# Two routed expert feed-forward layers around latent attention with rotary position embedding

A Trainium2 kernel in Tile, and a series of changes to it. Each change is traced through the code, then its result is given.

The kernel runs a routed expert layer, a latent attention layer and a second routed expert layer over B batches, with residual sums kept in the DRAM tiles `acc_d`. In each expert layer, rows are normed into `xn_d`, listed per expert in a table (filled by one-hot matmuls or by scatters through `tab_d`), gathered by index, multiplied on TensorE and added back by indirect DMA. The attention loop walks over (batch, head) items: `put_scores` runs ahead of the transposes and weighted sums, and query tiles are made two head pairs ahead. Side work is written as generators, which the lists `beside` and `asked` advance one part at a time between pieces of the main loop. Pools with a fixed number of slots per tag bound what is live, and the order in which the code writes accesses decides which access depends on which.

## The inputs

The reference program's inputs, by name, type and shape:

~~~text
L0_attn_hidden_states: float32 [4, 512, 256]
L0_attn_wq_a: float32 [256, 64]
L0_attn_q_a_norm_w: float32 [64]
L0_attn_wq_b: float32 [64, 2048]
L0_attn_wkv_a: float32 [256, 128]
L0_attn_kv_a_norm_w: float32 [64]
L0_attn_wkv_b: float32 [64, 2048]
L0_attn_wo: float32 [1024, 256]
L0_ffn_gate_kernel: float32 [256, 8]
L0_ffn_w0_kernel: float32 [8, 256, 512]
L0_ffn_w1_kernel: float32 [8, 256, 512]
L0_ffn_wo_kernel: float32 [8, 512, 256]
~~~

## The kernel

This version passes the check below. Parts that the changes do not touch are left out, as marked.

~~~python
import math
from contextlib import ExitStack
import concourse.bass as bass
import concourse.tile as tile
from concourse import mybir
from concourse.masks import make_identity, make_upper_triangular
from concourse._compat import with_exitstack
F32 = mybir.dt.float32
I32 = mybir.dt.int32
AF = mybir.ActivationFunctionType
ALU = mybir.AluOpType
AX = mybir.AxisListType
PSUM = bass.MemoryType.PSUM
P = 128
NH = 16
NOPE = 64
ROPE = 64
HALF = ROPE // 2
VDIM = 64
RANK = 64
QHEAD = NOPE + ROPE
LN_EPS = 1e-5
RMS_EPS = 1e-6
BIG = 3.0e38
LEAD = 1
@with_exitstack
def kernel_body(
    ctx: ExitStack,
    tc: tile.TileContext,
    x: bass.AP,
    wq_a: bass.AP,
    q_norm_w: bass.AP,
    wq_b: bass.AP,
    wkv_a: bass.AP,
    kv_norm_w: bass.AP,
# ... lines 36 to 44 left out
):
    nc = tc.nc
    B, S, D = x.shape
    NE, _, MLP = w0_k.shape
    NT = S // P
    DC = D // P
    MC = MLP // P
    NPAIR = NH // 2
    scale = QHEAD ** -0.5
    NG = B * NT
    NTOK = B * S
    WE = DC * MLP
    assert WE == MC * D
    NHI = P // NE
    NTILES = (2 * NTOK + (P - 1) * NE) // P
    def n_full(m):
        return -(-(2 * m * S - (P - 1) * NE) // P)
    const = ctx.enter_context(tc.tile_pool(name="const", bufs=1))
    wpool = ctx.enter_context(tc.tile_pool(name="weights", bufs=1))
    xpool = ctx.enter_context(tc.tile_pool(name="x", bufs=2))
    small = ctx.enter_context(tc.tile_pool(name="small", bufs=3))
    rt = ctx.enter_context(tc.tile_pool(name="route", bufs=1))
    bp = ctx.enter_context(tc.tile_pool(name="batch", bufs=2))
    tp = ctx.enter_context(tc.tile_pool(name="turned", bufs=1))
    tm = ctx.enter_context(tc.tile_pool(name="tmp", bufs=2))
    xp = ctx.enter_context(tc.tile_pool(name="xn", bufs=2))
    sp = ctx.enter_context(tc.tile_pool(name="scratch", bufs=1))
    qp = ctx.enter_context(tc.tile_pool(name="q", bufs=4))
    pp = ctx.enter_context(tc.tile_pool(name="p", bufs=2 * NT + LEAD))
    ptp = ctx.enter_context(tc.tile_pool(name="pt", bufs=2 * NT))
    ap = ctx.enter_context(tc.tile_pool(name="o", bufs=2))
    dp = ctx.enter_context(tc.tile_pool(name="dram", bufs=1, space=bass.MemoryType.DRAM))
    ps_a = ctx.enter_context(tc.tile_pool(name="ps_a", bufs=3, space=PSUM))
    ps_t = ctx.enter_context(tc.tile_pool(name="ps_t", bufs=2, space=PSUM))
    ps_p = ctx.enter_context(tc.tile_pool(name="ps_p", bufs=3, space=PSUM))
    xn_d = [dp.tile([NTOK + P, D], F32, name=f"xn_d{f}") for f in range(2)]
    acc_d = [dp.tile([NTOK + P, D], F32, name=f"acc_d{f}") for f in range(2)]
    tab_d = [dp.tile([P * P, 2], F32, name=f"tab_d{f}") for f in range(2)]
    mark_d = dp.tile([P, n_full(2)], F32, name="mark_d")
    def rows(t, b):
        return t[b * S : (b + 1) * S, :].rearrange("(t p) d -> p t d", p=P)
    xs = {}
    def load_x(b, src):
        xs[b] = xpool.tile([P, NT, D], F32, tag="x", name="x")
        nc.sync.dma_start(xs[b], src)
    ctx.enter_context(tc.manual_schedule(engines=None))
    def x_in(b):
        return x[b].rearrange("(t p) d -> p t d", p=P)
    for b in range(2):
        load_x(b, x_in(b))
    gate_sb = wpool.tile([P, DC, 32], F32, name="gate_sb")
    nc.vector.memset(gate_sb, 0.0)
    nc.scalar.dma_start(gate_sb[:, :, :NE], gate_k.rearrange("(c p) e -> p c e", p=P))
    w_sb = [wpool.tile([P, NE * WE], F32, name=f"w{i}_sb") for i in range(3)]
    def load_expert_weights(i):
        rows_of = (w0_k, w1_k, wo_k)[i].rearrange("e k m -> (e k) m")
        width = rows_of.shape[1]
        n = P * (2 * WE // width)
        for r in range(0, rows_of.shape[0], n):
            c0 = r // P * width
            nc.sync.dma_start(
                w_sb[i][:, c0 : c0 + 2 * WE].rearrange("p (k m) -> p k m", m=width),
                rows_of[r : r + n, :].rearrange("(k p) m -> p k m", p=P),
            )
    ident = const.tile([P, P], F32, name="ident")
    make_identity(nc, ident)
    eps_ln = const.tile([P, 1], F32, name="eps_ln")
    nc.vector.memset(eps_ln, LN_EPS)
    eps_rms = const.tile([P, 1], F32, name="eps_rms")
    nc.vector.memset(eps_rms, RMS_EPS)
    def counted(name, shape, pattern, base, mult, dt=F32):
        t = const.tile(shape, dt, name=name)
        nc.gpsimd.iota(
            t, pattern=pattern, base=base, channel_multiplier=mult,
            allow_small_or_imprecise_dtypes=True,
        )
        return t
# ... lines 122 to 126 left out
    ones = const.tile([P, P], F32, name="ones")
    nc.gpsimd.memset(ones, 1.0)
    below = const.tile([P, P], F32, name="below")
    make_upper_triangular(nc, below, 1.0, diag=False)
    c_i = counted("c_i", [P, 1], [[0, 1]], 0, 1, I32)
    h_i = const.tile([P, 1], I32, name="h_i")
    nc.vector.tensor_single_scalar(h_i, c_i, NHI - 1, ALU.bitwise_and)
    e_i = const.tile([P, 1], I32, name="e_i")
    nc.vector.tensor_single_scalar(e_i, c_i, NHI.bit_length() - 1, ALU.arith_shift_right)
    starts = const.tile([P, 1], F32, name="starts")
    nc.vector.tensor_scalar_mul(starts, h_i, float(P))
    ends = const.tile([P, 1], F32, name="ends")
    nc.vector.tensor_scalar_add(ends, starts, float(P))
    e_off = const.tile([P, 1], F32, name="e_off")
    nc.vector.tensor_scalar_mul(e_off, e_i, float(WE))
    key = const.tile([P, 1], F32, name="key")
    e_f = const.tile([P, 1], F32, name="e_f")
    nc.vector.tensor_copy(e_f, e_i)
    nc.vector.scalar_tensor_tensor(key, starts, NE / P, e_f, ALU.mult, ALU.add)
    before = counted("before", [P, NE, NHI], [[1, NE], [NE, NHI]], 0, 0)
    before = before.rearrange("p e h -> p (e h)")
    nc.vector.tensor_scalar(before, before, key, None, ALU.is_gt)
    zero = tm.tile([P, D], F32, tag="tmp", name="zero")
    nc.gpsimd.memset(zero, 0.0)
    def clear():
        for t in (xn_d[0], acc_d[0], xn_d[1], acc_d[1]):
            nc.gpsimd.dma_start(t[NTOK:, :], zero)
        for t in tab_d:
            nc.gpsimd.dma_start(t.rearrange("(c s) v -> c (s v)", s=P), zero)
    wqc = wpool.tile([P, DC, 2 * RANK], F32, name="wqc")
    wkpe = wpool.tile([P, DC, 2, ROPE], F32, name="wkpe")
    wne = wpool.tile([P, NPAIR, 2, RANK], F32, name="wne")
    wvo = wpool.tile([P, NPAIR, D], F32, name="wvo")
    nwq = const.tile([P, 1], F32, name="nwq")
    nwk = const.tile([P, 1], F32, name="nwk")
    cos_sb = const.tile([P, S], F32, name="cos_sb")
    sin_sb = const.tile([P, S], F32, name="sin_sb")
    kv_src = wkv_b.rearrange("r (h d) -> r h d", d=NOPE + VDIM)
    def load_folded():
        n = NH // 2
        st = []
        for half in range(2):
            heads = slice(half * n, (half + 1) * n)
            qk = ptp.tile([P, n, NOPE], F32, tag="pt", name="qk_st")
# ... lines 171 to 174 left out
            v = ap.tile([RANK, n, VDIM], F32, tag="o", name="v_st")
            nc.sync.dma_start(v, kv_src[:, heads, NOPE:])
            st.append({"qk": qk, "v": v})
        nc.sync.dma_start(wvo, wo_attn.rearrange("(c p) d -> p c d", p=P))
        for r0 in (0, RANK):
# ... lines 180 to 198 left out
    def fold_pieces(half, st):
        n = NPAIR // 2
        g0 = half * n
        def turn(s, r0, name):
            pt = ps_a.tile([P, n, RANK], F32, tag="a", name="pt_w")
            for g in range(n):
                nc.tensor.transpose(
                    pt[:, g, :],
                    s[r0 : r0 + RANK, 2 * g : 2 * g + 2, :].rearrange("r h d -> r (h d)"),
                    ident[r0 : r0 + RANK, r0 : r0 + RANK],
                )
            t = qp.tile([P, n, RANK], F32, tag="q", name=name)
            nc.scalar.copy(t, pt)
            return t
        def turn_qk():
            st["qkT"] = [turn(st["qk"], i * RANK, f"qkT{i}") for i in range(2)]
        def fold_q():
            pa = [ps_a.tile([RANK, n, RANK], F32, tag="a", name=f"pa{j}") for j in range(2)]
# ... lines 217 to 228 left out
        def turn_v():
            st["vT"] = turn(st["v"], 0, "vT")
        def fold_o(i0):
            pb = [ps_a.tile([P, 2, D], F32, tag="a", name=f"pb{j}") for j in range(2)]
# ... lines 233 to 246 left out
    class Beside:
        def __init__(self):
            self.todo = []
        def add(self, *parts):
            self.todo.extend(parts)
        def step(self, n=1):
            for _ in range(n):
                if self.todo and next(self.todo[0], self) is self:
                    self.todo.pop(0)
        def finish(self):
            while self.todo:
                self.step()
    H2 = NT // 2
    def stats(mv, xt, t):
        sb = small.tile([P, 6], F32, tag="st", name="st")
        nc.vector.bn_stats(sb, xt[:, t, :])
        nc.vector.bn_aggr(mv[:, t, :], sb)
    def inv_sqrt(y, x, n):
# ... lines 265 to 270 left out
        a = small.tile([P, n], F32, tag="newton", name="newton")
# ... lines 272 to 277 left out
    def minus_mean(mv, rstd):
        less = small.tile([P, NT], F32, tag="less", name="less")
        nc.vector.scalar_tensor_tensor(less, mv[:, :, 0], -1.0, rstd, ALU.mult, ALU.mult)
        return less
    def norm_rows(xn, b, half, mv, rstd, less):
        for i in range(H2):
            t = half * H2 + i
# ... lines 285 to 289 left out
            else:
# ... lines 291 to 293 left out
                )
    def store_rows(queue, f, b, half, xn):
        r0 = b * S + half * H2 * P
        queue.dma_start(
            xn_d[f][r0 : r0 + H2 * P, :].rearrange("(t p) d -> p t d", p=P), xn
        )
    def turn_rows(pt, xn):
        for c in range(DC):
            for t in range(H2):
                nc.tensor.transpose(
                    pt[:, c, t * P : (t + 1) * P], xn[:, t, c * P : (c + 1) * P], ident
                )
    def normed(b, s, store=None, then=None):
        mv = small.tile([P, NT, 2], F32, tag="mv", name="mv")
# ... lines 308 to 310 left out
        var = small.tile([P, NT], F32, tag="var", name="var")
        nc.vector.tensor_scalar_add(var, mv[:, :, 1], LN_EPS)
        rstd = small.tile([P, NT], F32, tag="rstd", name="rstd")
# ... lines 314 to 316 left out
        xn = [xp.tile([P, H2, D], F32, tag="xn", name="xn") for _ in range(2)]
# ... lines 318 to 326 left out
        s["xnT"] = tp.tile([P, DC, S], F32, tag="xnT", name="xnT")
        for half in range(2):
            yield
            pt = ps_p.tile([P, DC, H2 * P], F32, tag="p", name="pt_ln")
# ... lines 331 to 338 left out
    class Phase:
        def __init__(self, f):
            self.f = f
            self.run = rt.tile([P, NE], F32, name=f"run{f}")
            nc.gpsimd.memset(self.run, 0.0)
            self.tab = rt.tile([P, 2, P], F32, tag="tab", name="tab")
            self.filled = False
            self.in_a = None
            self.between = rt.tile([P, 1], F32, tag="between", name="between")
            self.written = []
        def scatter(self, s, k, t):
            nc.gpsimd.memset(self.between, 0.0)
            put = nc.gpsimd.indirect_dma_start(
                out=tab_d[self.f],
                out_offset=bass.IndirectOffsetOnAxis(ap=s["s_i"][:, k, t : t + 1], axis=0),
                in_=s["pair"][:, k, t, :],
                in_offset=None,
            )
            for other in self.written:
                tc.declare_no_dep(put.ins, other.ins, reason="other slots")
            self.written.append(put)
        def read(self):
            t = xp.tile([P, P, 2], F32, tag="xn", name="tabr")
            get = nc.sync.dma_start(t, tab_d[self.f].rearrange("(c s) v -> c s v", s=P))
            for put in self.written:
                tc.add_manual_dep(
                    get.ins, put.ins.name,
                    mybir.DependencyInfo(
                        mybir.DependencyClass.Sync, mybir.DependencyReason.DATA
                    ),
                    reason="reads every slot",
                )
            self.written.clear()
            return t
        def take(self, t, keep):
            for i in range(2):
                if keep:
                    nc.vector.tensor_add(self.tab[:, i], self.tab[:, i], t[:, :, i])
                else:
                    nc.vector.tensor_copy(self.tab[:, i], t[:, :, i])
    def slices(pool, tag):
        at = [S, None]
        def cut(name, shape, dt=F32):
            n = math.prod(shape[1:])
            if at[0] + n > S:
                at[:] = 0, pool.tile([P, S], F32, tag=tag, name="cut")
# ... lines 385 to 394 left out
    def gate(pl, xnT):
        for c in range(DC):
            for t in range(NT):
                nc.tensor.matmul(
                    pl[32 * t : 32 * (t + 1), :],
                    lhsT=gate_sb[:, c, :],
                    rhs=xnT(t)[:, c, :],
                    start=(c == 0),
                    stop=(c == DC - 1),
                )
    def choose(ph, s, lTs, b, cut):
        nt = NT * len(lTs)
        def bcast(v):
            return v.unsqueeze(2).to_broadcast([P, nt, NE])
        pg = ps_p.tile([P, nt, 32], F32, tag="p", name="pg")
# ... lines 410 to 448 left out
        pr = ps_p.tile([P, nt, NE], F32, tag="p", name="pr")
# ... lines 450 to 485 left out
    def one_hot(oh, s, k, t, engines):
        hi, lo = (s[v][:, k, t : t + 1] for v in ("hi", "lo"))
        if engines[0] is nc.scalar:
            nc.scalar.activation(oh[:, 0, :], iota, AF.Square, bias=hi, scale=-1.0)
            nc.scalar.activation(oh[:, 0, :], oh[:, 0, :], AF.Relu, bias=1.0, scale=-1.0)
        else:
            engines[0].tensor_scalar(oh[:, 0, :], iota, hi, 1.0, ALU.is_equal, ALU.mult)
        for m in range(2):
            engines[1 + m].tensor_scalar(
                oh[:, 1 + m, :], iota, lo, s["pair"][:, k, t, m : m + 1],
                ALU.is_equal, ALU.mult,
            )
    def put(pt, oh, first, last):
        nc.tensor.matmul(
            pt.rearrange("p i l -> p (i l)"),
            lhsT=oh[:, 0, :],
            rhs=oh[:, 1:, :].rearrange("p i l -> p (i l)"),
            start=first,
            stop=last,
        )
    def route_first(ph):
        s = {}
        V, A, G = nc.vector, nc.scalar, nc.gpsimd
        mv, rstd, less, xn, xnT = {}, {}, {}, {}, {}
        def dev(b):
            rstd[b] = small.tile([P, NT], F32, tag="rstd", name="rstd")
            nc.scalar.activation(rstd[b], mv[b][:, :, 1], AF.Sqrt, bias=eps_ln)
        def rows_of(b):
            nc.vector.reciprocal(rstd[b], rstd[b])
            less[b] = minus_mean(mv[b], rstd[b])
            for half in range(2):
                xn[b, half] = ptp.tile([P, H2, D], F32, tag="pt", name="xn")
                norm_rows(xn[b, half], b, half, mv[b], rstd[b], less[b] if half else None)
                store_rows(nc.gpsimd, ph.f, b, half, xn[b, half])
        def turned(b, half, eng):
            pt = ps_a.tile([P, DC, H2 * P], F32, tag="a", name="pt_ln")
            turn_rows(pt, xn[b, half])
            xnT[b, half] = pp.tile([P, DC, H2 * P], F32, tag="p", name="xnT")
            if eng is A:
                nc.scalar.copy(xnT[b, half], pt)
            else:
                nc.vector.tensor_copy(xnT[b, half], pt)
        lT = pp.tile([P, 2, P], F32, tag="p", name="lT")
        def gated(b):
            pl = ps_p.tile([P, P], F32, tag="p", name="pl")
            gate(pl, lambda t: xnT[b, t // H2][:, :, t % H2 * P : (t % H2 + 1) * P])
            nc.scalar.copy(lT[:, b, :], pl)
        for b in range(2):
            mv[b] = small.tile([P, NT, 2], F32, tag="mv", name="mv")
# ... lines 535 to 554 left out
        for f in (
            lambda: None, fold[0][0], lambda: None, fold[0][1], lambda: None, lambda: None,
            lambda: next(listed), lambda: next(listed),
        ):
            f()
            next(parts, None)
        fold[1][0]()
        next(listed)
# ... lines 563 to 569 left out
        pt = ps_a.tile([P, 2, P], F32, tag="a", name="ptab")
        of = [(A, V, V), (V, V, V), (A, V, V), (G, V, G)]
        for j in range(2 * nt):
            oh = pp.tile([P, 3, P], F32, tag="p", name="oh")
# ... lines 574 to 579 left out
    def route_second(ph):
        s = {}
        lTs = []
        for b in range(2, B):
            yield from normed(b, s, ph.f)
            yield
            pl = ps_p.tile([P, P], F32, tag="p", name="pl")
            gate(pl, lambda t: s["xnT"][:, :, t * P : (t + 1) * P])
            lTs.append(ap.tile([P, P], F32, tag="o", name="lT"))
            nc.scalar.copy(lTs[-1], pl)
            yield
        nt = NT * len(lTs)
        yield
        yield from choose(ph, s, lTs, 2, slices(qp, "q"))
        n = nt // 2
        for t in range(0, n, 2):
            for k in range(2):
                for i in range(2):
                    ph.scatter(s, k, t + i)
                    oh = ap.tile([P, 3, P], F32, tag="o", name="oh")
                    one_hot(oh, s, k, n + t + i, [nc.vector] * 3)
                    if i == 0:
                        yield
                        pt = ps_p.tile([P, 2, P], F32, tag="p", name="ptab")
                    else:
                        yield
                    put(pt, oh, i == 0, i == 1)
                yield
                nc.vector.tensor_add(ph.tab, ph.tab, pt)
    def route_one(ph, b, then=None):
        s = {}
        yield from normed(b, s, ph.f, then)
        yield
        pl = ps_p.tile([P, P], F32, tag="p", name="pl")
        gate(pl, lambda t: s["xnT"][:, :, t * P : (t + 1) * P])
        yield
        lT = xp.tile([P, P], F32, tag="xn", name="lT")
        nc.scalar.copy(lT, pl)
        yield
        yield from choose(ph, s, [lT], b, slices(sp, "cut"))
        for k in range(2):
            for t in range(NT):
                ph.scatter(s, k, t)
                yield
    def list_tiles(ph, n, m, split=0, read=None):
        last = m == B
        res = {"rows": NTOK + P if last else m * S}
        def flags(name, n=1):
            return [rt.tile([P, 1], F32, name=f"{name}{i}{ph.f}{last}") for i in range(n)]
        def parts():
            if read is not None:
                back = ph.read()
                if read:
                    yield
                    yield
                    yield
            wide = sp.tile([P, NE, NHI], F32, tag="cut", name="wide")
            nc.vector.tensor_copy(wide, ph.run.unsqueeze(2).to_broadcast([P, NE, NHI]))
            yield
            pn = ps_p.tile([P, 1], F32, tag="p", name="pn_c")
            nc.tensor.matmul(
                pn, lhsT=wide.rearrange("p e h -> p (e h)"), rhs=ones[:, :1],
                start=True, stop=True,
            )
            yield
            if not last:
# ... lines 646 to 648 left out
                nc.vector.tensor_tensor(ph.begun, pn, starts, ALU.is_gt)
            else:
                any_, first, rest = flags("take", 3)
                nc.vector.tensor_tensor(any_, pn, starts, ALU.is_gt)
                if split:
                    nc.vector.tensor_tensor(rest, pn, ends, ALU.is_ge)
                    nc.vector.tensor_sub(first, any_, rest)
                    nc.vector.tensor_sub(rest, rest, ph.in_a)
                else:
                    nc.vector.tensor_sub(first, ph.begun, ph.in_a)
                    nc.vector.tensor_sub(rest, any_, ph.begun)
                take = [first, rest]
            yield
            po = ps_p.tile([P, 2], F32, tag="p", name="po_c")
            nc.tensor.matmul(po[:, :1], lhsT=before, rhs=take[0], start=True, stop=True)
            if last:
                nc.tensor.matmul(po[:, 1:], lhsT=ones, rhs=take[0], start=True, stop=False)
                nc.tensor.matmul(po[:, 1:], lhsT=before, rhs=take[1], start=False, stop=True)
            yield
            pos = small.tile([P, 2], F32, tag="pos", name="pos")
            nc.vector.tensor_copy(pos[:, : len(take)], po[:, : len(take)])
            sel2 = rt.tile([P, 2, NTILES], F32, tag=f"sel{last}", name="sel")
            for i, t in enumerate(take):
# ... lines 672 to 674 left out
            if last:
                nc.vector.tensor_add(sel2[:, 0, :n], sel2[:, 0, :n], sel2[:, 1, :n])
            else:
                (ph.in_a,) = flags("in_a")
                nc.vector.tensor_scalar(
                    ph.in_a, pos[:, :1], float(n), take[0], ALU.is_lt, ALU.mult
                )
            if split:
                nc.vector.tensor_scalar_mul(
                    sel2[:, 1, split:n], sel2[:, 0, split:n], float(NTOK)
                )
            if read is not None:
                yield
                ph.take(back, read)
            yield
            sel = sel2[:, 0, :n]
            px = ps_p.tile([P, 3, NTILES], F32, tag="p", name="px")
            n1 = split if split else n
            res["idx"] = rt.tile([P, NTILES], I32, tag=f"idx{last}", name="idx")
            nc.tensor.matmul(
                px[:, 0, :n1], lhsT=ph.tab[:, 0, :], rhs=sel[:, :n1], start=True, stop=True
            )
            if split:
                more = sel2[:, 1, n1:n]
                nc.tensor.matmul(
                    px[:, 0, n1:n], lhsT=ph.tab[:, 0, :], rhs=sel[:, n1:],
                    start=True, stop=False,
                )
                nc.tensor.matmul(px[:, 0, n1:n], lhsT=ones, rhs=more, start=False, stop=True)
            nc.tensor.matmul(
                px[:, 1, :n], lhsT=ph.tab[:, 1, :], rhs=sel, start=True, stop=True
            )
            nc.tensor.matmul(px[:1, 2, :n], lhsT=e_off, rhs=sel, start=True, stop=True)
            yield
            nc.vector.tensor_scalar(res["idx"][:, :n1], px[:, 0, :n1], spare, None, ALU.add)
            if split:
                nc.vector.tensor_scalar(
                    res["idx"][:, n1:n], px[:, 0, n1:n], spare, float(-NTOK),
                    ALU.add, ALU.add,
                )
            res["w"] = rt.tile([P, NTILES], F32, tag=f"wt{last}", name="wt")
            nc.vector.tensor_copy(res["w"][:, :n], px[:, 1, :n])
            res["off"] = rt.tile([1, NTILES], I32, tag=f"off{last}", name="off")
            nc.vector.tensor_copy(res["off"][:, :n], px[:1, 2, :n])
        return res, parts()
    HELD = 2
    flat_out = out.rearrange("b s d -> (b s) d")
    def ffn_tiles(f, jobs, final=None):
        n = len(jobs)
        xg, xT = {}, {}
        def gather(j):
            if j >= n:
                return
            res, i = jobs[j]
            xg[j] = ptp.tile([P, D], F32, tag="pt", name="xg")
            nc.gpsimd.indirect_dma_start(
                out=xg[j],
                out_offset=None,
                in_=xn_d[f][: res["rows"], :],
                in_offset=bass.IndirectOffsetOnAxis(ap=res["idx"][:, i : i + 1], axis=0),
            )
        def turn(j):
            if j >= n:
                return
            pt = ps_t.tile([P, DC, P], F32, tag="t", name="pt_x")
            for c in range(DC):
                nc.tensor.transpose(pt[:, c, :], xg[j][:, c * P : (c + 1) * P], ident)
            del xg[j]
            xT[j] = ptp.tile([P, DC, P], F32, tag="pt", name="xT")
            nc.vector.tensor_copy(xT[j], pt)
        def hidden(j):
# ... lines 746 to 754 left out
            for w in range(2):
                p = ps_a.tile([P, MLP], F32, tag="a", name=f"h{w}")
                for c in range(DC):
# ... lines 758 to 763 left out
                    )
                ph.append(p)
            del xT[j]
            g = pp.tile([P, MLP], F32, tag="p", name="g")
            nc.scalar.activation(g, ph[0], AF.Silu)
            it = pp.tile([P, MLP], F32, tag="p", name="it")
            nc.vector.tensor_mul(it, g, ph[1])
            return off, it
        def turn_hidden(it):
            pt = ps_t.tile([P, MC, P], F32, tag="t", name="pt_i")
            for m in range(MC):
                nc.tensor.transpose(pt[:, m, :], it[:, m * P : (m + 1) * P], ident)
            iT = pp.tile([P, MC, P], F32, tag="p", name="iT")
            nc.scalar.copy(iT, pt)
            return iT
        def project(j, off, iT):
            res, i = jobs[j]
            py = ps_p.tile([P, D], F32, tag="p", name="py")
            for m in range(MC):
# ... lines 783 to 788 left out
                )
            direct = final is not None and j >= final
            y_pool, y_tag = (ptp, "pt") if direct else (pp, "p")
            y = y_pool.tile([P, D], F32, tag=y_tag, name="yo")
            nc.vector.tensor_scalar_mul(y, py, res["w"][:, i : i + 1])
            dst = flat_out if direct else acc_d[f][: res["rows"], :]
            held.append((dst, res["idx"][:, i : i + 1], y))
            if not direct or j >= final + HELD:
                for dst, idx, y in held:
                    nc.gpsimd.indirect_dma_start(
                        out=dst,
                        out_offset=bass.IndirectOffsetOnAxis(ap=idx, axis=0),
                        in_=y,
                        in_offset=None,
                        compute_op=ALU.add,
                    )
                held.clear()
            if final is not None and j == final - 1:
                for r in range(0, NTOK, NTOK // 4):
                    r = slice(r, r + NTOK // 4)
                    nc.sync.dma_start(
                        flat_out[r, :].rearrange("(p r) d -> p (r d)", p=P),
                        acc_d[f][r, :].rearrange("(p r) d -> p (r d)", p=P),
                    )
        held = []
# ... lines 814 to 817 left out
        yield -1
        todo = None
        for j in range(n):
            gather(j + 2)
# ... lines 822 to 824 left out
            yield j
            if todo is not None:
                project(*todo)
            yield j
# ... lines 829 to 832 left out
    def rope(lo, hi, src, pool, tag):
        tcos = pool.tile([P, S], F32, tag=tag, name="tcos")
        nc.vector.tensor_mul(tcos, src, cos_sb)
        yield
        tsin = pool.tile([P, S], F32, tag=tag, name="tsin")
        nc.vector.stream_shuffle(tsin, src, swap)
        yield
        nc.gpsimd.tensor_mul(tsin, tsin, sin_sb)
        yield
        nc.gpsimd.tensor_add(hi, tcos[ROPE:], tsin[ROPE:])
        yield
        nc.gpsimd.tensor_add(lo, tcos[:ROPE], tsin[:ROPE])
    st = {}
    def prepare(b):
        s = st.setdefault(b, {})
        yield from normed(b, s)
        yield
        pk = ps_p.tile([P, S], F32, tag="p", name="pk")
        for c in range(DC):
            nc.tensor.matmul(
                pk,
# ... lines 854 to 858 left out
        s["k"] = [bp.tile([P, S], F32, tag=f"k{j}", name=f"k{j}") for j in range(2)]
        yield
        yield from rope(s["k"][1][:ROPE], s["k"][0][ROPE:], pk, xp, "xn")
        yield
        pj = ps_p.tile([P, NT, 2, RANK], F32, tag="p", name="pj")
        for t in range(NT):
            for c in range(DC):
                nc.tensor.matmul(
                    pj[:, t].rearrange("p j r -> p (j r)"),
                    lhsT=s["xnT"][:, c, t * P : (t + 1) * P],
                    rhs=wqc[:, c, :],
                    start=(c == 0),
                    stop=(c == DC - 1),
                )
        yield
        sq = xp.tile([P, NT, 2, RANK], F32, tag="xn", name="sq")
        nc.scalar.activation(sq, pj, AF.Square)
        yield
        rr = small.tile([P, NT * 2], F32, tag="rr", name="rr")
        nc.vector.tensor_reduce(
            rr, sq.rearrange("p t j r -> p (t j) r"), AX.X, ALU.add
        )
        ms = small.tile([P, NT * 2], F32, tag="ms", name="ms")
        nc.vector.tensor_scalar(ms, rr, 1.0 / RANK, RMS_EPS, ALU.mult, ALU.add)
        yield
        yield from inv_sqrt(rr, ms, NT * 2)
        yield
        low = bp.tile([P, NT, 3, RANK], F32, tag="low", name="low")
# ... lines 887 to 892 left out
        yield
        nc.gpsimd.tensor_copy(low[:, :, 2, :], low[:, :, 0, :])
        s["low"] = low
        s["q"] = bp.tile([P, S], F32, tag="lq", name="lq")
        for i in range(2):
            yield
            pt = ps_p.tile([P, S], F32, tag="p", name="plow")
# ... lines 900 to 906 left out
            a, c = slice(0, RANK), slice(RANK, P)
            hq, hk = (a, c) if i == 0 else (c, a)
            nc.vector.tensor_scalar_mul(s["q"][hq], pt[hq], nwq[hq])
            nc.vector.tensor_scalar_mul(s["k"][1 - i][hk], pt[hk], nwk[hk])
        s["ready"] = True
    def queries(b, g, qs):
        assert "ready" in st[b]
        lq = st[b]["q"]
        pn = ps_p.tile([P, S], F32, tag="p", name="pn")
        pe = ps_p.tile([P, S], F32, tag="p", name="pe")
        w = wne[:, g].rearrange("p j r -> p (j r)")
        for ps, h in ((pe, slice(RANK, P)), (pn, slice(0, RANK))):
            nc.tensor.matmul(ps, lhsT=w[h], rhs=lq[h], start=True, stop=True)
        qs.extend(qp.tile([P, S], F32, tag="q", name=f"q{j}") for j in range(2))
        yield
        turning = rope(qs[1][:ROPE], qs[0][ROPE:], pe, tm, "tmp")
        for j in range(2):
            next(turning)
            r = slice(j * RANK, (j + 1) * RANK)
            nc.scalar.copy(qs[j][r], pn[r])
            yield
        yield from turning
    def scores(b, h, t, qT):
        ps = ps_a.tile([P, S], F32, tag="a", name="ps")
        nc.tensor.matmul(
            ps,
            lhsT=qT[:, t * P : (t + 1) * P],
            rhs=st[b]["k"][h % 2],
            start=True,
            stop=True,
        )
        nm = small.tile([P, 1], F32, tag="nm", name="nm")
        nc.vector.tensor_reduce(nm, ps, AX.X, ALU.max, negate=True)
        pr = pp.tile([P, S], F32, tag="p", name="pr")
        sm = small.tile([P, 1], F32, tag="sm", name="sm")
        nc.scalar.activation(pr, ps, AF.Exp, bias=nm, accum_out=sm)
        return pr, sm
    def divide(pr, sm):
        nc.vector.reciprocal(sm, sm)
        nc.gpsimd.tensor_scalar(pr, pr, sm, 1.0, ALU.mult, ALU.mult)
    def turn_probs(probs, kc):
        pt = ps_t.tile([P, S], F32, tag="t", name="pt")
        for t in range(NT):
            nc.tensor.transpose(
                pt[:, t * P : (t + 1) * P], probs[t][:, kc * P : (kc + 1) * P], ident
            )
        s = ptp.tile([P, S], F32, tag="pt", name="pT")
        if kc % 2 == 0:
            nc.vector.tensor_copy(s, pt)
        else:
            nc.scalar.copy(s, pt)
        return s
    def weigh(b, kc, pts, po):
        for j in range(2):
            nc.tensor.matmul(
                po[j * RANK : (j + 1) * RANK],
                lhsT=st[b]["low"][:, kc, 1, :],
                rhs=pts[j],
                start=(kc == 0),
                stop=(kc == NT - 1),
            )
    def out_project(b, g0, oTs, half):
        po = ps_p.tile([P, 2, D], F32, tag="p", name="pwo")
        for j in range(2):
            t = 2 * half + j
            for i, oT in enumerate(oTs):
                nc.tensor.matmul(
# ... lines 974 to 976 left out
                    start=(i == 0),
                    stop=(i == len(oTs) - 1),
                )
        def add():
            xh = xs[b][:, 2 * half : 2 * half + 2, :]
            nc.vector.tensor_add(xh, po, xh)
        return add
    items = [(b, h) for b in range(B) for h in range(NH)]
    n_items = len(items)
    qs, probs, pts, oTs, sums = {}, {}, {}, [], {}
    o_ps = None
    def put_queries(p):
        if p < n_items // 2:
            b, h = items[2 * p]
            qs[p] = []
            yield from queries(b, h // 2, qs[p])
    def put_scores(k):
        i, t = divmod(k, NT)
        if i < n_items:
            b, h = items[i]
            pr, sums[k] = scores(b, h, t, qs[i // 2][h % 2])
            probs.setdefault(i, []).append(pr)
    def put_divide(k):
        i, t = divmod(k, NT)
        if i < n_items:
            divide(probs[i][t], sums.pop(k))
    def put_weigh(i, kcs):
        nonlocal o_ps
        b, h = items[i]
        if kcs[0] == 0:
            o_ps = ps_a.tile([P, S], F32, tag="a", name="po")
        for kc in kcs:
            weigh(b, kc, [pts.pop((i - 1, kc)), pts.pop((i, kc))], o_ps)
        if kcs[-1] == NT - 1:
            oT = ap.tile([P, S], F32, tag="o", name="oT")
            nc.scalar.copy(oT, o_ps)
            oTs.append(oT)
    def put_out(i, half):
        b, h = items[i]
        add = out_project(b, h // 2 - 1, oTs, half)
        if half == 1:
            oTs.clear()
        return add
    def finish_x(i):
        b, h = items[i]
        if h == NH - 1:
            nc.sync.dma_start(rows(acc_d[1], b), xs[b])
    folded = load_folded()
    for i in range(2):
        load_expert_weights(i)
    one, two = Phase(0), Phase(1)
    fold = [fold_pieces(half, folded[half]) for half in range(2)]
    list_a = route_first(one)
    for b in range(2, B):
        load_x(b, x_in(b))
    load_expert_weights(2)
    beside = Beside()
    n_a = n_full(2)
    list_b, listing = list_tiles(one, NTILES - n_a, B, read=True)
    jobs = [(list_a, i) for i in range(n_a)]
    jobs += [(list_b, i) for i in range(NTILES - n_a)]
# ... lines 1038 to 1043 left out
    nc.sync.dma_start(
        acc_d[0][:NTOK, :].rearrange("(p r) d -> p (r d)", p=P),
        x.rearrange("b s d -> (b s) d").rearrange("(p r) d -> p (r d)", p=P),
    )
    load_attention()
    next(tiles)
    beside.add(route_second(one), listing)
    done = (2 * 2 * S + (P - 1) * NE) // P
    place = 0
    for j in tiles:
        place = place + 1 if place < 4 else 1
        if j < n_a - 2:
            beside.step(3 if j < 2 else 2)
            if j == n_a - 3 and place == 4:
                beside.finish()
        elif j == done + 1 and place == 1:
            load_x(0, rows(acc_d[0], 0))
        elif j == done + 2 and place == 1:
            load_x(1, rows(acc_d[0], 1))
            beside.add(prepare(0), put_queries(0), put_queries(1))
        elif j > done + 3:
            beside.step()
    beside.finish()
    n_a = n_full(B - 1)
    list_a, listing = list_tiles(two, n_a, B - 1, read=False)
    jobs = [(list_a, i) for i in range(n_a)]
    list_b, listing_b = list_tiles(two, NTILES - n_a, B, NE, read=False)
    jobs += [(list_b, i) for i in range(NTILES - n_a)]
    tiles = ffn_tiles(1, jobs, n_a + NE)
    for k in range(NT + LEAD):
        put_scores(k)
        put_divide(k)
    asked = Beside()
    late = []
    for i, (b, h) in enumerate(items):
        if h == 1:
            if b > 0:
                load = None
                if b + 1 < B:
                    load = lambda b=b: load_x(b + 1, rows(acc_d[0], b + 1))
                beside.add(route_one(two, b - 1, load))
            if b == B - 1:
                beside.add(listing)
            if b + 1 < B:
                beside.add(prepare(b + 1))
        for kc in range(NT):
            at = NT * (h % 2) + kc
            k = (i + 1) * NT + LEAD + kc
            put_scores(k)
            pts[i, kc] = turn_probs(probs[i], kc)
            for f in late:
                f()
            late.clear()
            if at == 1 and i > 0:
                put_weigh(i - 1, (2, 3))
            elif at == 7:
                put_weigh(i, (0, 1))
            elif at == 3 and h % 4 == 0 and i > 1:
                late.append(put_out(i - 1, 0))
            elif at == 4 and h % 4 == 1 and i > 1:
                late.append(put_out(i - 2, 1))
                late.append(lambda i=i: finish_x(i - 2))
            elif at == 5:
                asked.add(put_queries((i + 3) // 2))
            if kc % 2:
                beside.step()
            else:
                asked.step()
            put_divide(k)
            if kc % 2:
                asked.step()
                if at in (1, 7):
                    beside.step()
            else:
                beside.step()
        probs.pop(i)
    beside.finish()
    next(tiles)
    put_weigh(n_items - 1, (2, 3))
# ... lines 1123 to 1125 left out
    next(tiles)
    beside.add(route_one(two, B - 1), listing_b)
    for j in tiles:
        if j < n_a - 2:
            beside.step()
        elif j == n_a - 2:
            beside.finish()
def _rope_tables(seq):
    import numpy as np
    base, factor, fast, slow, orig, mscale = 10000.0, 40.0, 32.0, 1.0, 512, 0.707
    exponents = np.arange(0, ROPE, 2, dtype=np.float64) / ROPE
    extra = 1.0 / base**exponents
    inter = 1.0 / (factor * base**exponents)
    def corr(rot):
        return ROPE * math.log(orig / (rot * 2 * math.pi)) / (2 * math.log(base))
    low = max(math.floor(corr(fast)), 0)
    high = min(math.ceil(corr(slow)), ROPE - 1)
    if low == high:
        high = high + 0.001
# ... lines 1145 to 1149 left out
    cos_t = np.tile(np.repeat(c, 2, axis=0), (2, 1)).astype(np.float32)
    sin_t = np.stack([-s, s], axis=1).reshape(ROPE, seq)
    sin_t = np.tile(sin_t, (2, 1)).astype(np.float32)
    return cos_t, sin_t
_INS = [
# ... lines 1155 to 1167 left out
def kernel(**inputs):
    import numpy as np
    import concourse.bacc as bacc
    from concourse.bass_utils import run_bass_kernel_spmd
    nc = bacc.Bacc("TRN2", target_bir_lowering=False, num_devices=1)
    arrays, args = {}, []
# ... lines 1174 to 1176 left out
    for name, a in feeds:
        arrays[f"in_{name}_dram"] = a
        args.append(
            nc.dram_tensor(
# ... lines 1181 to 1183 left out
    args.append(nc.dram_tensor("out_0_dram", shape, F32, kind="ExternalOutput").ap())
# ... lines 1185 to 1189 left out
~~~

## The check

Each version is built for the chip and then run in the instruction-level simulator with its race detector on. The run must end, and the outputs must be finite and agree with the reference within bounds. A version can fail by a data race (a PSUM bank conflict among them), a semaphore race, a deadlock, NaN or inf, wrong values, a read of memory that it has not written, or a refusal by the build. The simulator fills memory that was never written with NaN and refuses most reads of bytes that still belong to an earlier tile. Tile gives a tile its slot at its first write; tiles of one tag take their slots in the order in which the code first writes them, while other ready work may be reordered; a deadlock over slots is found when the kernel is built.

## Change 1, to the kernel above

~~~diff
--- before.py
+++ after.py
@@ -629,10 +629,6 @@
         def parts():
             if read is not None:
                 back = ph.read()
-                if read:
-                    yield
-                    yield
-                    yield
             wide = sp.tile([P, NE, NHI], F32, tag="cut", name="wide")
             nc.vector.tensor_copy(wide, ph.run.unsqueeze(2).to_broadcast([P, NE, NHI]))
             yield
@@ -1053,7 +1049,7 @@
     for j in tiles:
         place = place + 1 if place < 4 else 1
         if j < n_a - 2:
-            beside.step(3 if j < 2 else 2)
+            beside.step(2)
             if j == n_a - 3 and place == 4:
                 beside.finish()
         elif j == done + 1 and place == 1:
@@ -1103,7 +1099,7 @@
             elif at == 4 and h % 4 == 1 and i > 1:
                 late.append(put_out(i - 2, 1))
                 late.append(lambda i=i: finish_x(i - 2))
-            elif at == 5:
+            elif at == 6:
                 asked.add(put_queries((i + 3) // 2))
             if kc % 2:
                 beside.step()
~~~

The change drops three yields after `ph.read()` in `list_tiles`, steps `beside` twice after each yield of every early tile, and queues `put_queries` at `at == 6`. Two things are to be checked: whether `asked` writes both halves of each `qs` tile before the first `put_scores` that reads it, and whether the listing fills `list_b`'s `idx` before `gather` uses it.

`NT` is 4, since the chunk pairs are `(0, 1)` and `(2, 3)`, and every `kc` holds one `asked.step()` behind its `put_scores(k)`. With `k = (i + 1) * NT + LEAD + kc`, the first score of a new pair stands at `at == 3` and that of its odd head at `at == 7`. Queued at `at == 6`, `queries` is stepped at 6, 7, 0, 1 and 2 before `at == 3`. Steps 2 and 3 copy from `pn` into `qs[0]` and `qs[1]`, and step 5 adds `hi`, which is `qs[0][ROPE:]`. Step 6, at `at == 3` behind the score, adds `lo`, `qs[1][:ROPE]`, four `kc` before `at == 7`. Both tiles are complete when read.

The first job of `list_b` is `jobs[n_a]`, reached by `gather(j + 2)` at `j = n_a - 2`. `beside.finish()` hangs on `j == n_a - 3 and place == 4`, where no step count enters, and it loops until `todo` is empty. The last part of `listing` writes `res["idx"]`. The dropped yields were pauses: `ph.take(back, read)` still follows `ph.read()`. The indices are therefore written first.

Verdict: it passes the check.

Result: the version passed the check.

## Change 2, on top of change 1

~~~diff
--- before.py
+++ after.py
@@ -69,7 +69,7 @@
     tm = ctx.enter_context(tc.tile_pool(name="tmp", bufs=2))
     xp = ctx.enter_context(tc.tile_pool(name="xn", bufs=2))
     sp = ctx.enter_context(tc.tile_pool(name="scratch", bufs=1))
-    qp = ctx.enter_context(tc.tile_pool(name="q", bufs=4))
+    qp = ctx.enter_context(tc.tile_pool(name="q", bufs=3))
     pp = ctx.enter_context(tc.tile_pool(name="p", bufs=2 * NT + LEAD))
     ptp = ctx.enter_context(tc.tile_pool(name="pt", bufs=2 * NT))
     ap = ctx.enter_context(tc.tile_pool(name="o", bufs=2))
@@ -1099,7 +1099,7 @@
             elif at == 4 and h % 4 == 1 and i > 1:
                 late.append(put_out(i - 2, 1))
                 late.append(lambda i=i: finish_x(i - 2))
-            elif at == 6:
+            elif at == 5:
                 asked.add(put_queries((i + 3) // 2))
             if kc % 2:
                 beside.step()
~~~

The change cuts pool `qp` from four buffers to three and queues `put_queries` at `at == 5` again. Two things are to be checked: whether the tiles of `put_queries(0)` and `put_queries(1)` all get slots although `put_scores` is written after both, and whether the `q` tiles live at once in `fold_pieces` and `choose` fit three slots.

`put_queries(0)` and `put_queries(1)` both sit in `beside`, and `beside.finish()` drains them before `for k in range(NT + LEAD):` writes the first `put_scores(k)`. Each call draws two tiles of tag `q`, first written by `nc.scalar.copy(qs[j][r], pn[r])`. Pair 0's `q0` and `q1` and pair 1's `q0` fill three slots. Pair 1's `q1` is the fourth, and its copy waits on ScalarE.

The first slot that could come free is that of pair 0's `q0`, read by `put_scores(0)` to `put_scores(3)`. Those four matmuls need `ps` tiles from `ps_a`, which has three slots, so the fourth needs the first score's `AF.Exp` activation to finish. Under `tc.manual_schedule(engines=None)` that activation is written behind the copy, and the Trainium skill (PSUM — Partial Sum Buffer) calls ScalarE's queue strict FIFO. The copy waits for the slot, the slot for the fourth matmul, the matmul for the activation, and the activation for the copy.

At the second place, `turn` draws two `q` tiles in `turn_qk` and one in `turn_v`, three per half. The two pairs need four.

Verdict: it deadlocks.

Result: the version deadlocked.

~~~text
DeadlockException: Deadlock detected!
Tile q1_2435 (needed by I-2456, InstTensorCopy from kernel.py::922) is waiting for a slot of tag 'q' of pool 'q' (bufs=3); all of that tag's slots are held by q0_2356, q0_2434, q1_2357.
If the tiles on a line above must be live at the same time, raise bufs= for their tag or give some of them another tag.
  line 1181, in kernel: with tile.TileContext(nc) as tc:
~~~

## Change 3, on top of change 1

~~~diff
--- before.py
+++ after.py
@@ -1099,7 +1099,7 @@
             elif at == 4 and h % 4 == 1 and i > 1:
                 late.append(put_out(i - 2, 1))
                 late.append(lambda i=i: finish_x(i - 2))
-            elif at == 6:
+            elif at == 5:
                 asked.add(put_queries((i + 3) // 2))
             if kc % 2:
                 beside.step()
~~~

The change moves the queueing of `put_queries` from `at == 6` back to `at == 5`. Two things are to be checked: whether the new pair's `q` tiles find free slots in `qp` while `put_scores` still reads the previous pair, and whether its `tcos` and `tsin` get their two `tmp` slots at the earlier steps.

`qp` has four slots. Let pair p be the one in the loop when `put_queries((i + 3) // 2)` queues pair p+2 at `at == 5`. With `k = (i + 1) * NT + LEAD + kc`, pair p's `q0` was last read at `at == 6` of pair p-1, and its `q1` at `at == 2` of pair p. Only the two tiles of pair p+1 are still being read. The first write of the new `qs[0]` is the copy in the second step, at `at == 6`, and that of `qs[1]` comes at `at == 7`. Two tiles in use and two new ones make four, and every matmul that frees a slot is written before the copy that takes it.

`tcos` is written in the second step, at `at == 6`, and `tsin` in the third, at `at == 7`. Their last readers, the two adds, are steps 5 and 6, at `at == 1` and `at == 2`. The next pair's `tcos` comes at the following `at == 6`, and `asked` pops one generator before it starts another. So `queries` holds two `tmp` tiles at a time. All six steps precede the score at `at == 3`.

Verdict: it passes the check.

Result: the version passed the check.

## Change 4, on top of change 3

~~~diff
--- before.py
+++ after.py
@@ -1049,7 +1049,7 @@
     for j in tiles:
         place = place + 1 if place < 4 else 1
         if j < n_a - 2:
-            beside.step(2)
+            beside.step(3 if j < 2 else 2)
             if j == n_a - 3 and place == 4:
                 beside.finish()
         elif j == done + 1 and place == 1:
~~~

The change steps `beside` three times instead of twice after each yield of the first two tiles. Two things are to be checked: whether the denser `route_second` work and `ffn_tiles` can share the `ps_p` slots without a circular wait, and whether `ph.read()` still follows every `scatter` into `tab_d` that it must see.

`ps_p` has three slots. In `ffn_tiles`, `project` takes `py`, and `nc.vector.tensor_scalar_mul(y, py, res["w"][:, i : i + 1])` reads it in the same call, so `py` is not live across a yield. In `route_second`, `pl` is read by `nc.scalar.copy(lTs[-1], pl)` with no yield between, and one `ptab` tile stays live until `nc.vector.tensor_add(ph.tab, ph.tab, pt)`. `choose` draws `pg` and `pr`, two tiles. Even with both live at a pause, one slot is left for `py`. The release of `py` needs only the VectorE multiply written right behind its matmuls, and no later step of `beside`. The third step moves the pauses and closes no circle: the kernel above steps by the same counts and passes, so `route_second` pauses where it does there, and the listing holds one of `pn_c`, `po_c` and `px` at a time.

`beside.add(route_second(one), listing)` puts the two generators in a list, and `step` advances `self.todo[0]` and pops it only when it is exhausted. Every `ph.scatter(s, k, t + i)` of `route_second` is therefore written before `listing` begins with `ph.read()`, whatever the number of steps. `read` then adds a `Sync` dependency for each entry of `self.written`, so the load waits for the scatters still in that list.

Verdict: it passes the check.

Result: the version passed the check.

## Change 5, on top of change 1

~~~diff
--- before.py
+++ after.py
@@ -835,9 +835,9 @@
         yield
         nc.gpsimd.tensor_mul(tsin, tsin, sin_sb)
         yield
+        nc.gpsimd.tensor_add(lo, tcos[:ROPE], tsin[:ROPE])
+        yield
         nc.gpsimd.tensor_add(hi, tcos[ROPE:], tsin[ROPE:])
-        yield
-        nc.gpsimd.tensor_add(lo, tcos[:ROPE], tsin[:ROPE])
     st = {}
     def prepare(b):
         s = st.setdefault(b, {})
@@ -1049,7 +1049,7 @@
     for j in tiles:
         place = place + 1 if place < 4 else 1
         if j < n_a - 2:
-            beside.step(2)
+            beside.step(3 if j < 2 else 2)
             if j == n_a - 3 and place == 4:
                 beside.finish()
         elif j == done + 1 and place == 1:
~~~

The change makes `rope` write `lo` one step before `hi` and steps `beside` three times after each yield of the first two tiles. Two things are to be checked: whether `qs[0][ROPE:]` is written before the `put_scores` at `at == 3` reads it, given queueing at `at == 6`, and whether the listing fills `list_b`'s `idx` before `gather` reads it.

`put_queries` is queued at `at == 6`, and each `kc` holds one `asked.step()` behind its `put_scores(k)`. Steps fall at 6, 7, 0, 1 and 2, five in all, before the new pair's first score at `at == 3`. In `queries`, the first three steps reach `tsin` and both copies from `pn`, the fourth multiplies by `sin_sb`, and the fifth now adds `lo`, `qs[1][:ROPE]`. The add into `hi`, `qs[0][ROPE:]`, is the sixth step, written behind that score.

Pairs 0 and 1 were drained before the loop and took the four `q` slots. Pair 2 is the first to come through `asked`, at `i = 1`, and its `q0` reuses the slot of pair 0's `q0`, free since `put_scores(3)`. At `i = 2`, `at == 3`, the matmul reads `qT[:, t * P : (t + 1) * P]` on all 128 partitions. Rows 64 to 127 still hold pair 0's queries, and no dependency makes the matmul wait for an add written later. A chip would compute wrong scores.

At the second place, `beside.finish()` at `j == n_a - 3` empties `todo` before `gather(n_a)`, so `list_b` is filled.

Verdict: it reads memory that it has not written, or goes out of bounds.

Result: the version read memory that it had not written, or went out of bounds.

~~~text
RuntimeError: Attempt to read data for sbuf tensor q0_2708 (id: 466) accessed memory that's potentially conflicting with
  - q0_2356 (line 916, id: 389)
~~~

## Change 6, on top of change 1

~~~diff
--- before.py
+++ after.py
@@ -1074,10 +1074,9 @@
     for i, (b, h) in enumerate(items):
         if h == 1:
             if b > 0:
-                load = None
+                beside.add(route_one(two, b - 1))
                 if b + 1 < B:
-                    load = lambda b=b: load_x(b + 1, rows(acc_d[0], b + 1))
-                beside.add(route_one(two, b - 1, load))
+                    load_x(b + 1, rows(acc_d[0], b + 1))
             if b == B - 1:
                 beside.add(listing)
             if b + 1 < B:
~~~

The change calls `load_x` for batch `b + 1` directly at `h == 1` instead of passing it to `route_one` as `load`. Two things are to be checked: whether the new `x` tile can take its slot although `finish_x` and `normed` access `xs[b - 1]` later in the code, and whether `acc_d[0]` holds finished rows for `b + 1` by then.

Pool `x` has two slots, held by the tiles of `load_x(0, rows(acc_d[0], 0))` and `load_x(1, rows(acc_d[0], 1))`. At `b = 1`, `h = 1`, item 17, `load_x(2, ...)` is written ahead of the `kc` loop. Its `nc.sync.dma_start(xs[b], src)` is the first write of a third `x` tile.

`xs[1]` still has the adds of batch 1's `out_project` to come, so `xs[0]` would have to leave. Item 15 is the last head of batch 0. At `i = 17`, `at == 4`, `late` receives `finish_x(i - 2)`, which at `at == 5` writes `nc.sync.dma_start(rows(acc_d[1], b), xs[b])` from `xs[0]`. That store is on `nc.sync` too, behind the load under `tc.manual_schedule(engines=None)`. The Trainium skill (DMA: Bandwidth & Descriptors) puts a DMA's semaphore wait on the issuing sequencer, before dispatch. The load waits for a slot, the slot for the store, and the store for the load.

At the second place, `for j in tiles:` has exhausted phase 0, so the additions into `acc_d[0]` are written before the load. The data are in order; two slots for three tiles stop the build.

Verdict: it deadlocks.

Result: the version deadlocked.

~~~text
DeadlockException: Deadlock detected!
Tile x_4030 (needed by I-4031, InstDMACopy from kernel.py::89) is waiting for a slot of tag 'x' (without tag= or offset=, a tile's tag is its name) of pool 'x' (bufs=2); all of that tag's slots are held by x_1837, x_1878.
Tile lT_4332 (needed by I-4333, InstTensorCopy from kernel.py::617) is waiting for a slot of tag 'xn' of pool 'xn' (bufs=2); all of that tag's slots are held by xn_4187, xn_4188.
If the tiles on a line above must be live at the same time, raise bufs= for their tag or give some of them another tag.
  line 1180, in kernel: with tile.TileContext(nc) as tc:
~~~
